# A change to a kernel

A Trainium2 kernel in raw Bass. Each change is traced through the code before it is run; then its result is given, and at the end why.

## The inputs

The reference program's inputs, by name, type and shape:

~~~text
x: float32 [2, 512, 128]
ctx_768: float32 [2, 32, 96]
L0_attn_W_attn: float32 [128, 384]
L0_attn_b_attn: float32 [384]
L0_attn_W_proj: float32 [128, 128]
L0_attn_b_proj: float32 [128]
L0_xattn_Wq: float32 [128, 1024]
L0_xattn_Wk: float32 [96, 1024]
L0_xattn_Wv: float32 [96, 1024]
L0_xattn_Wo: float32 [1024, 128]
L0_xattn_bo: float32 [128]
L0_ffn_router_w: float32 [8, 128]
L0_ffn_gate_w: float32 [8, 352, 128]
L0_ffn_up_w: float32 [8, 352, 128]
L0_ffn_down_w: float32 [8, 128, 352]
~~~

## The kernel

This version passes the check below. Parts that the changes do not touch are left out, as marked.

~~~python
from contextlib import ExitStack
import concourse.bass as bass
from concourse import mybir
F32 = mybir.dt.float32
BF16 = mybir.dt.bfloat16
I32 = mybir.dt.int32
ALU = mybir.AluOpType
ACT = mybir.ActivationFunctionType
AX = mybir.AxisListType
P = 128
B, T, D = 2, 512, 128
QT = T // P
NT = B * QT
H, DH = 16, 8
GH = 4
NG = B * H // GH
GPB = H // GH
SC = 9 * DH
MP = 2
SA = SC + MP
VW = 32
CT, CW = 32, 96
XH, XD = 16, 64
XC = XH * XD // P
XS = XH * CT
E, I = 8, 352
IC = 3
IR = I - 2 * P
PW = 2 * D + 1
RR = 32
STRIPS = P // RR
NU = (NT * P + E * (RR - 1)) // RR
NS = -(-NU // STRIPS)
READS = ((0, 1), (1, 3), (3, 6), (6, NS))
FILLS = 5
WARM_AGAIN = 3
WARM_LATER = 20
WARM = 12
YB = 4
EPS = 1e-5
LN3_LAG = 4
TA = 5
ROUND = float(1 << 23)
UNITS = 12
KU = 2 * QT
CONST_W = 3 * P + NS * STRIPS + E + NT
def max_units():
    units = []
    for qt in reversed(range(QT)):
        heads = {3: 1, 2: 1, 1: 2, 0: 2}[qt]
        units += [(qt, j, heads) for j in range(0, GH, heads)]
    return units
def decoder_layer(nc, x, ctx_t, w_attn, b_attn_qk, b_attn_v, w_proj, b_proj, wq_t, wk, wv, wo, bo,
                  router_t, gate_up, down, consts, out):
    units = max_units()
    assert len(units) == UNITS
    with ExitStack() as ctx:
        def sb(name, shape, dt=F32):
            return ctx.enter_context(nc.sbuf_tensor(name, shape, dt))
        def sem(name):
            return ctx.enter_context(nc.semaphore(name))
        q_parts_dram = nc.dram_tensor("q_parts_dram", (B, 3, DH, H, T), BF16, kind="Internal").ap()
        k_parts_dram = nc.dram_tensor("k_parts_dram", (B, 5, DH, H, T), BF16, kind="Internal").ap()
        routed_dram = nc.dram_tensor("routed_dram", (NS * P, PW), F32, kind="Internal").ap()
        cst = sb("cst", [P, CONST_W])
        ident = cst[:, 0:P]
        o0 = 3 * P
        unit_index = cst[:, o0:o0 + NS * STRIPS]
# ... lines 69 to 88 left out
        xn_t = sb("xn_t", [P, B, T])
        stat = sb("stat", [P, 3, NT, 6])
        mv = sb("mv", [P, 3, NT, 2])
        var_eps = sb("var_eps", [P, 2, NT])
# ... lines 93 to 129 left out
        a_sb = sb("a_sb", [P, B, XS])
        bm_sb = sb("bm_sb", [P, B, 4, D])
        attn_t = xn[:, 0:QT, :].rearrange("p t d -> p (t d)")
        xn2 = xn[:, QT:NT, :]
        xn2_t = xn_t
        xn3_t = sb("xn3_t", [P, P])
        x1 = sb("x1", [P, NT, D])
        xm = sb("xm", [P, 2, XH])
        xe = sb("xe", [P, 2, XS])
        xp = sb("xp", [P, 2, XS])
        xs_sum = sb("xs_sum", [P, 2, XH])
        xp_t = sb("xp_t", [P, 2, XS])
        row = sb("row", [P, NT, PW])
        xn3, x2 = row[:, :, 0:D], row[:, :, D:2 * D]
        row_token = row[:, :, 2 * D].bitcast(I32)
        logit_max = sb("logit_max", [P, NT])
# ... lines 146 to 153 left out
        shift = sb("shift", [P, E])
        beyond = sb("beyond", [P, NT - TA, E])
        slot_e = sb("slot_e", [P, NT, E])
        slot_f = sb("slot_f", [P, NT])
# ... lines 158 to 162 left out
        empty_row = sb("empty_row", [P, PW])
        routed_t = sb("routed_t", [P, 2, P])
        act_gate = sb("act_gate", [P, 2, I])
        hidden = sb("hidden", [P, 2, I])
        warm = sb("warm", [P, T], BF16)
        warm_act = sb("warm_act", [P, 1])
        ps = ctx.enter_context(nc.psum_tensor("ps", [P, 8, T], F32))
        names = """x0_in x1_in warm_ready ln1_sums w_attn_in bias_in const_in ctx_in wkv_in wqo_in proj_in xbias_in
            router_in experts_in const_ready ones_ready dve_chain pool_chain ln1_stats rstd1
            xn_ready xn_tr xn_t_ready qk_mm v_mm v_ready full_ready hi_ready rest_ready mid_ready
            low_ready parts_out0 parts_out1 stack0_first stack0_in stack1_first stack1_in ones_in
            kt_mm kt_read vt_mm vt_read kv_blk_zero a_mm a_read bm_mm bm_read unit_ready unit_read
            mparts_ready m_tr m_t_ready m_rows_even m_rows_odd st_ready exp_done masked pv_done
            o_copied o_tr attn_ready attn_tr attn_t_ready x1_mm x1_ready ln2_stats xn2_ready xn2_tr
            xn2_t_ready xs_mm ln2_sums ln3_sums xmax_ready xsum_ready xsub_ready xexp_done
            xinv_ready xp_ready xp_tr xp_t_ready x2_mm x2_ready ln3_stats xn3_ready xn3_tr
            xn3_t_ready logits_mm chosen_ready counts_mm slot_ready experts_known zero_ready
            zero_out scattered routed_in0 routed_in1 routed_in2 routed_in3 routed_tr routed_t_ready
            gate_mm up_mm silu_done hidden_ready hidden_tr hidden_t_ready y_mm y_ready out_done0
            out_done1 out_done2 out_done3 units_counted beyond_found old_slots beyond_chosen
            shift_known units_placed unit_batch_known bm_ready rstd2 rstd3 vg_ready xb_ready
            gate_up_copied down_copied last_down_copied""".split()
        s = {n: sem(n) for n in names}
        block = ctx.enter_context(nc.Block())
        def bank(n):
            return ps[:, n, :]
        def logits(lo, hi):
            return bank(5 if lo < TA else 1)[:, lo * E:hi * E]
        S_BANK = (0, 1)
        ST_BANK = (2, 4)
        O_BANK = 6
        MISC = 7
        PREP_BANK = (0, 6)
        def tile_offsets(engine, which, n, most):
            registers = [engine.alloc_register(f"offset{which}_{n}_{j}") for j in range(STRIPS)]
            engine.load(registers, unit_expert[0:1, which, STRIPS * n:STRIPS * (n + 1)])
            return [engine.snap(reg, donate=True, min_val=0, max_val=most) for reg in registers]
        @block.sync
        def _(sp):
            sp.dma_start(x_sb[:, 0:QT, :], x[0].rearrange("(t p) d -> p t d", p=P)).then_inc(s["x0_in"], 16)
            sp.dma_start(cst[:], consts).then_inc(s["const_in"], 16)
            sp.dma_start(w_attn_sb[:], w_attn).then_inc(s["w_attn_in"], 16)
            sp.dma_start(x_sb[:, QT:NT, :], x[1].rearrange("(t p) d -> p t d", p=P)).then_inc(s["x1_in"], 16)
            sp.dma_start(ctx_sb[:], ctx_t).then_inc(s["ctx_in"], 16)
            sp.dma_start(wk_sb, wk).then_inc(s["wkv_in"], 16)
            sp.dma_start(wv_sb, wv).then_inc(s["wkv_in"], 16)
            sp.dma_start(wq_sb, wq_t.rearrange("(c p) d -> p c d", p=P)).then_inc(s["wqo_in"], 16)
            sp.dma_start(wo_sb, wo.rearrange("(c p) d -> p c d", p=P)).then_inc(s["wqo_in"], 16)
            def max_rows(i):
                sp.wait_ge(s["m_t_ready"], i + 1)
                for c in range(MP):
                    sp.dma_start(qs[SC + c:SC + c + 1, GH * i:GH * (i + 1), :],
                                 m_t[GH * c:GH * (c + 1), :]).then_inc(s["m_rows_odd" if i % 2 else "m_rows_even"], 16)
            for b in range(B):
                out_sem = s[f"parts_out{b}"]
                for p, ready in enumerate(("hi_ready", "mid_ready", "low_ready")):
                    for w, dst in ((0, q_parts_dram), (1, k_parts_dram)):
                        sp.wait_ge(s[ready], 2 * b + w + 1)
                        if w == 1 and p < 2:
                            sp.dma_start(dst[b, p:p + 4:3].rearrange("c d h t -> (d h) c t"),
                                         part[:, w, p, b, :].unsqueeze(1).to_broadcast([P, 2, T])).then_inc(out_sem, 16)
                        else:
                            sp.dma_start(dst[b, p], part[:, w, p, b, :]).then_inc(out_sem, 16)
                sp.wait_ge(out_sem, 16 * 6)
# ... lines 227 to 254 left out
        def _(act):
            def copy(dst, src):
                return nc.scalar.activation(dst, src, ACT.Copy)
            act.dma_start(b_qk_sb[:], b_attn_qk).then_inc(s["bias_in"], 16)
            act.dma_start(b_v_sb[:], b_attn_v.partition_broadcast(P)).then_inc(s["bias_in"], 16)
            act.wait_ge(s["warm_ready"], 1)
            nc.scalar.activation(warm_act[:], warm[:, 0:1], ACT.Exp)
            def transposed(b):
                act.wait_ge(s["xn_tr"], b + 1)
                copy(xn_t[:, b, :], bank(b)).then_inc(s["xn_t_ready"], 1)
            def qk_parts(b):
                act.wait_ge(s["bias_in"], 32)
                for w in range(2):
                    n = 2 * b + w
                    act.wait_ge(s["qk_mm"], n + 1)
                    nc.scalar.activation(full[:, w, b, :], bank(2 + w), ACT.Identity,
                                         bias=b_qk_sb[:, w:w + 1]).then_inc(s["full_ready"], 1)
                    nc.scalar.activation(part[:, w, 0, b, :], bank(2 + w), ACT.Identity,
                                         bias=b_qk_sb[:, w:w + 1]).then_inc(s["hi_ready"], 1)
                for w in range(2):
                    act.wait_ge(s["rest_ready"], 2 * b + w + 1)
                    copy(part[:, w, 1, b, :], rest[:, w, b, :]).then_inc(s["mid_ready"], 1)
            def context(w, product, read, blk):
                act.wait_ge(s["kv_blk_zero"], 2)
                act.wait_ge(s[product], 1)
                for half in range(2):
                    rows = slice(64 * half, 64 * half + 64)
                    copy(blk[rows, :, :, half, :], ps[rows, 4 + w, :].rearrange("p (c b j) -> p c b j", c=XC, b=B))\
                        .then_inc(s[read], 1)
            transposed(0)
# ... lines 285 to 296 left out
            for n in range(2):
                act.wait_ge(s["a_mm"], n + 1)
                copy(a_sb[:, :, n * 256:(n + 1) * 256].rearrange("p b (c j) -> p b c j", c=4),
                     ps[:, 2 + n, :].rearrange("p (c b j) -> p b c j", c=4, b=B)).then_inc(s["a_read"], 1)
            def o_copy(i):
                act.wait_ge(s["pv_done"], QT * (i + 1))
                if i >= 1:
                    act.wait_ge(s["o_tr"], i)
                copy(o_sb[:, :], bank(O_BANK)).then_inc(s["o_copied"], 1)
            def m_copy(i):
                act.wait_ge(s["m_tr"], i + 1)
                if i >= 1:
                    act.wait_ge(s["m_rows_even" if i % 2 else "m_rows_odd"], 16 * MP * ((i - 1) // 2 + 1))
                copy(m_t[:, :], bank(MISC)[0:MP * GH, 0:T // 2].bitcast(BF16)).then_inc(s["m_t_ready"], 1)
            def exps(i, kt):
                for pair in range(2):
                    u = KU * i + 2 * kt + pair
                    act.wait_ge(s["st_ready"], u + 1)
                    if i >= 1:
                        act.wait_ge(s["pv_done"], QT * (i - 1) + kt + 1)
                    bk = ST_BANK[pair]
                    nc.scalar.activation(probs[:, kt, 2 * pair:2 * pair + 2, kt * P:T],
                                         ps[:, bk:bk + 2, kt * P:T], ACT.Exp,
                                         scale=float(DH) ** -0.5).then_inc(s["exp_done"], 1)
            m_copy(0)
            act.wait_ge(s["bm_mm"], 1)
            copy(bm_sb[:].rearrange("p b c d -> p (b c d)"),
                 ps[:, 4:6, :].rearrange("p a n -> p (a n)")).then_inc(s["bm_read"], 1)
            for i in range(NG):
                exps(i, 0)
                if i >= 1:
                    o_copy(i - 1)
                if i + 1 < NG:
                    m_copy(i + 1)
                for kt in range(1, QT):
                    exps(i, kt)
            o_copy(NG - 1)
            def norm3(t):
                act.wait_ge(s["rstd3"], t + 1)
                nc.scalar.activation(xn3[:, t, :], x2[:, t, :], ACT.Identity, scale=rstd3[:, t:t + 1],
                                     bias=shift3[:, t:t + 1]).then_inc(s["xn3_ready"], 1)
            def st_d(t):
                act.wait_ge(s["xsub_ready"], t + 1)
                nc.scalar.activation(xe[:, t % 2, :], xe[:, t % 2, :], ACT.Exp,
                                     scale=float(XD) ** -0.5).then_inc(s["xexp_done"], 1)
            def st_e(t):
                act.wait_ge(s["xp_tr"], t + 1)
                if t >= 2:
                    act.wait_ge(s["x2_mm"], t - 1)
                copy(xp_t[:, t % 2, :], bank(4)).then_inc(s["xp_t_ready"], 1)
            def st_f(t):
                act.wait_ge(s["xn3_tr"], t + 1)
                if t >= 1:
                    act.wait_ge(s["logits_mm"], t)
                copy(xn3_t[:], bank(2)[:, 0:P]).then_inc(s["xn3_t_ready"], 1)
            for step in range(2, NT + 5):
                late = step >= NT + 2
                for fn, lag in ((st_d, 2), (st_e, 3), (norm3, 5), (st_f, 5)) if late else \
                        ((st_d, 2), (norm3, 5), (st_e, 3), (st_f, 5)):
                    if 0 <= step - lag < NT:
                        fn(step - lag)
                if step == 2:
                    act.wait_ge(s["attn_tr"], 2)
                    act.wait_ge(s["x1_mm"], 1)
                    copy(attn_t[:], bank(PREP_BANK[1])).then_inc(s["attn_t_ready"], 1)
                if step == QT:
                    act.wait_ge(s["xn2_tr"], 2)
                    copy(xn2_t[:, 1, :], bank(PREP_BANK[1])).then_inc(s["xn2_t_ready"], 1)
            def mx_a(n):
                act.wait_ge(s["routed_tr"], n + 1)
                if n >= 2:
                    act.wait_ge(s["up_mm"], n - 1)
                copy(routed_t[:, n % 2, :], bank(0)[:, 0:P]).then_inc(s["routed_t_ready"], 1)
            def mx_b(n):
                act.wait_ge(s["gate_mm"], n + 1)
                if n >= 2:
                    act.wait_ge(s["hidden_ready"], n - 1)
                nc.scalar.activation(act_gate[:, n % 2, :], bank(1 + n % 2)[:, 0:I], ACT.Silu)\
                    .then_inc(s["silu_done"], 1)
            def mx_c(n):
                act.wait_ge(s["hidden_tr"], n + 1)
                if n >= 2:
                    act.wait_ge(s["y_mm"], n - 1)
                copy(hidden_t[:, n % 2, 0:2, :], bank(5)[:, 0:2 * P].rearrange("p (c q) -> p c q", c=2))
                copy(hidden_t[0:IR, n % 2, 2, :], bank(5)[0:IR, 2 * P:3 * P]).then_inc(s["hidden_t_ready"], 1)
            def copy_down(n):
                if n >= 2:
                    act.wait_ge(s["y_mm"], n - 1)
                offs = tile_offsets(act, 1, n, (E - 1) * IC * D)
                for j, off in list(enumerate(offs))[1:STRIPS - 1]:
                    copy(down_unit[:, n % 2, j - 1, :], down_sb[:, bass.ds(off, IC * D)])\
                        .then_inc(s["down_copied"], 1)
            nc.scalar.activation(warm_act[:], warm[:, 0:1], ACT.Silu)
# ... lines 390 to 393 left out
            for step in range(NS + 4):
                for fn, lag in ((mx_a, 0), (mx_b, 1), (mx_c, 2)):
                    if 0 <= step - lag < NS:
                        fn(step - lag)
                if 2 <= step - 2 < NS:
                    copy_down(step - 2)
        @block.gpsimd
        def _(pool):
# ... lines 402 to 408 left out
            def link(ins):
                chain[0] += 1
                ins.then_inc(s["pool_chain"], 1)
                pool.wait_ge(s["pool_chain"], chain[0])
            def inv_std(ln, b):
                pool.wait_ge(s[f"ln{ln + 1}_stats"], QT * (b + 1))
                tiles = slice(b * QT, (b + 1) * QT)
                link(nc.gpsimd.tensor_scalar(var_eps[:, ln, tiles], mv[:, ln, tiles, 1], EPS, None, ALU.add))
                nc.gpsimd.tensor_tensor(rstd[:, ln, tiles], var_eps[:, ln, tiles], neg_half[:, tiles], ALU.pow)\
                    .then_inc(s[f"rstd{ln + 1}"], 1)
# ... lines 419 to 426 left out
            pool.wait_ge(s["xbias_in"], 32)
            nc.gpsimd.tensor_tensor(xb[:], x_sb[:], b_proj_sb[:, :].unsqueeze(1).to_broadcast([P, NT, D]), ALU.add)\
                .then_inc(s["xb_ready"], 1)
            pool.wait_ge(s["bm_read"], 1)
            first_head = bm_sb[0:CT, :, 0, :]
            nc.gpsimd.tensor_tensor(first_head, first_head, bo_sb[0:CT, :].unsqueeze(1).to_broadcast([CT, B, D]),
                                    ALU.add).then_inc(s["bm_ready"], 1)
            pool.wait_ge(s["v_ready"], B)
            for i in range(NG):
# ... lines 436 to 449 left out
            def inv_std3(t):
                pool.wait_ge(s["ln3_stats"], t + 1)
                link(nc.gpsimd.tensor_scalar(var3[:, t:t + 1], mv[:, 2, t, 1:2], EPS, None, ALU.add))
                nc.gpsimd.tensor_scalar(neg_mean[:, t:t + 1], mv[:, 2, t, 0:1], -1.0, None, ALU.mult)
                link(nc.gpsimd.tensor_tensor(rstd3[:, t:t + 1], var3[:, t:t + 1], neg_half[:, 0:1], ALU.pow))
                nc.gpsimd.tensor_tensor(shift3[:, t:t + 1], neg_mean[:, t:t + 1], rstd3[:, t:t + 1], ALU.mult)\
                    .then_inc(s["rstd3"], 1)
            def probabilities(t):
                pool.wait_ge(s["xinv_ready"], t + 1)
                if t >= 2:
                    pool.wait_ge(s["xp_tr"], t - 1)
                nc.gpsimd.tensor_tensor(xp[:, t % 2, :].rearrange("p (h j) -> p h j", h=XH),
                                        xe[:, t % 2, :].rearrange("p (h j) -> p h j", h=XH),
                                        xs_sum[:, t % 2, :].unsqueeze(2).to_broadcast([P, XH, CT]), ALU.mult)\
                    .then_inc(s["xp_ready"], 1)
# ... lines 465 to 472 left out
            for t in range(NT):
                pool.wait_ge(s["xn3_ready"], t + 1)
                pool.wait_ge(s["x2_ready"], t + 1)
                pool.wait_ge(s["slot_ready"], 1 if t < TA else 2)
                nc.gpsimd.indirect_dma_start(routed_dram, bass.IndirectOffsetOnAxis(ap=slot[:, t:t + 1], axis=0),
                                             row[:, t, :], None).then_inc(s["scattered"], 16)
# ... lines 479 to 488 left out
        def _(dve):
            chain = [0]
            def link(ins):
                chain[0] += 1
                ins.then_inc(s["dve_chain"], 1)
                dve.wait_ge(s["dve_chain"], chain[0])
            v = nc.vector
            for b in range(B):
                dve.wait_ge(s[f"x{b}_in"], 16)
                for t in range(b * QT, (b + 1) * QT):
                    v.bn_stats(stat[:, 0, t, :], x_sb[:, t, :]).then_inc(s["ln1_sums"], 1)
                for t in range(b * QT, (b + 1) * QT):
                    dve.wait_ge(s["ln1_sums"], t + 1)
                    v.bn_aggr(mv[:, 0, t, :], stat[:, 0, t, :]).then_inc(s["ln1_stats"], 1)
                if b == 0:
                    v.memset(ones_bf[:], 1.0)
# ... lines 505 to 515 left out
            for b in range(B):
# ... lines 517 to 530 left out
                v.tensor_tensor(v_sb[:, b * QT:(b + 1) * QT, :, :].rearrange("p t h d -> p t (h d)"),
                                ps[:, 6 + b, :].rearrange("p (t n) -> p t n", t=QT),
                                b_v_sb[:, :].unsqueeze(1).to_broadcast([P, QT, D]), ALU.add)\
                    .then_inc(s["v_ready"], 1)
            def maxima(i, lo, hi):
                if lo == 0 and i >= 2:
                    dve.wait_ge(s["mparts_ready"], i - 1)
                for u in range(lo, hi):
                    qt, j, heads = units[u]
                    dve.wait_ge(s["unit_ready"], UNITS * i + u + 1)
                    w = (qt + 1) * P
                    v.tensor_reduce(mx[:, i % 2, qt, j:j + heads],
                                    bank(S_BANK[u % 2])[:, 0:heads * w].rearrange("p (h k) -> p h k", h=heads),
                                    AX.X, ALU.max).then_inc(s["unit_read"], 1)
            def max_parts(i):
                dve.wait_ge(s["unit_read"], UNITS * (i + 1))
                if i >= 1:
                    dve.wait_ge(s["m_tr"], i)
                hi, low = mparts[:, :, 0, :], mparts[:, :, 1, :]
                link(v.tensor_scalar(hi, mx[:, i % 2], -1.0, None, ALU.mult))
                v.scalar_tensor_tensor(out=low, in0=mx[:, i % 2], scalar=-1.0, in1=hi, op0=ALU.mult,
                                       op1=ALU.subtract).then_inc(s["mparts_ready"], 1)
            def attn_out(i):
                dve.wait_ge(s["o_tr"], i + 1)
                o = bank(MISC).rearrange("p (t h w) -> p t h w", t=QT, h=GH)
                link(v.reciprocal(den[:], o[:, :, :, DH]))
                b, g = i // GPB, i % GPB
                v.tensor_tensor(attn[:, b * QT:(b + 1) * QT, GH * g:GH * (g + 1), :], o[:, :, :, 0:DH],
                                den[:].unsqueeze(3).to_broadcast([P, QT, GH, DH]), ALU.mult)\
                    .then_inc(s["attn_ready"], 1)
# ... lines 561 to 563 left out
            def x1_add(b):
                dve.wait_ge(s["x1_mm"], b + 1)
                dve.wait_ge(s["xb_ready"], 1)
                tiles = slice(b * QT, (b + 1) * QT)
                v.tensor_tensor(x1[:, tiles, :], bank(PREP_BANK[b] + 1).rearrange("p (t d) -> p t d", t=QT),
                                xb[:, tiles, :], ALU.add).then_inc(s["x1_ready"], 1)
            def ln2_sums(b):
                dve.wait_ge(s["x1_ready"], b + 1)
                for t in range(b * QT, (b + 1) * QT):
                    v.bn_stats(stat[:, 1, t, :], x1[:, t, :]).then_inc(s["ln2_sums"], 1)
            def ln2_stats(b):
                for t in range(b * QT, (b + 1) * QT):
                    dve.wait_ge(s["ln2_sums"], t + 1)
                    v.bn_aggr(mv[:, 1, t, :], stat[:, 1, t, :]).then_inc(s["ln2_stats"], 1)
            def norm2(b):
                dve.wait_ge(s["rstd2"], b + 1)
                dve.wait_ge(s["ln2_stats"], QT * (b + 1))
                if b >= 1:
                    dve.wait_ge(s["xn2_tr"], b)
                for t in range(b * QT, (b + 1) * QT):
                    v.tensor_scalar(xn2[:, t % QT, :], x1[:, t, :], mv[:, 1, t, 0:1], rstd[:, 1, t:t + 1],
                                    ALU.subtract, ALU.mult).then_inc(s["xn2_ready"], 1)
            for i in range(NG):
# ... lines 587 to 596 left out
                if i + 2 < NG:
                    maxima(i + 2, 6, UNITS)
                    max_parts(i + 2)
                if i == NG - 2:
                    x1_add(0)
                    ln2_sums(0)
                    ln2_stats(0)
                    norm2(0)
            def heads(ap):
                return ap.rearrange("p (h j) -> p h j", h=XH)
            def over_keys(ap):
                return ap.unsqueeze(2).to_broadcast([P, XH, CT])
            def xmax(t):
                dve.wait_ge(s["xs_mm"], t + 1)
                v.tensor_reduce(xm[:, t % 2, :], heads(bank(t % 2)), AX.X, ALU.max).then_inc(s["xmax_ready"], 1)
            def xsub(t):
                dve.wait_ge(s["xmax_ready"], t + 1)
                if t >= 2:
                    dve.wait_ge(s["xp_ready"], t - 1)
                v.tensor_tensor(heads(xe[:, t % 2, :]), heads(bank(t % 2)), over_keys(xm[:, t % 2, :]),
                                ALU.subtract).then_inc(s["xsub_ready"], 1)
            def xsum(t):
                dve.wait_ge(s["xexp_done"], t + 1)
                v.tensor_reduce(xs_sum[:, t % 2, :], heads(xe[:, t % 2, :]), AX.X, ALU.add).then_inc(s["xsum_ready"], 1)
            def xinv(t):
                dve.wait_ge(s["xsum_ready"], t + 1)
                v.reciprocal(xs_sum[:, t % 2, :], xs_sum[:, t % 2, :]).then_inc(s["xinv_ready"], 1)
            def x2_add(t):
                dve.wait_ge(s["x2_mm"], t + 1)
                v.tensor_tensor(x2[:, t, :], bank(3)[:, 0:P], x1[:, t, :], ALU.add).then_inc(s["x2_ready"], 1)
            def ln3_sums(t):
                dve.wait_ge(s["x2_ready"], t + 1)
                v.bn_stats(stat[:, 2, t, :], x2[:, t, :]).then_inc(s["ln3_sums"], 1)
            def ln3_stats(t):
                dve.wait_ge(s["ln3_sums"], t + 1)
                v.bn_aggr(mv[:, 2, t, :], stat[:, 2, t, :]).then_inc(s["ln3_stats"], 1)
            xmax(0)
            xsub(0)
            attn_out(NG - 1)
            def step_work(step):
                for fn, lag in ((xsub, 2), (xmax, 1), (xsum, 2), (x2_add, 4), (xinv, 2), (ln3_sums, 4), (ln3_stats, 4)):
                    if 0 <= step - lag < NT and (step, fn) != (2, xsub):
                        fn(step - lag)
                    if (step, fn) == (3, xmax):
                        x1_add(1)
                        ln2_sums(1)
                        ln2_stats(1)
                    if (step, fn) == (4, xmax):
                        norm2(1)
            def choose(batch, lo, hi):
                dve.wait_ge(s["logits_mm"], hi)
                n = hi - lo
                lg = logits(lo, hi).rearrange("p (t e) -> p t e", t=n)
                link(v.tensor_reduce(logit_max[:, lo:hi], lg, AX.X, ALU.max))
                if n <= 2:
                    for t in range(lo, hi):
                        ranked = v.scalar_tensor_tensor(out=first[:, t], in0=lg[:, t - lo], scalar=logit_max[:, t:t + 1],
                                                        in1=first_rank, op0=ALU.is_equal, op1=ALU.mult)
                    link(ranked)
                else:
                    link(v.tensor_tensor(first[:, lo:hi], lg, logit_max[:, lo:hi].unsqueeze(2).to_broadcast([P, n, E]),
                                         ALU.is_equal))
                    link(v.tensor_tensor(first[:, lo:hi], first[:, lo:hi],
                                         first_rank.unsqueeze(1).to_broadcast([P, n, E]), ALU.mult))
                link(v.tensor_reduce(first_max[:, lo:hi], first[:, lo:hi], AX.X, ALU.max))
                v.tensor_tensor(chosen_bf[:, lo:hi], first[:, lo:hi],
                                first_max[:, lo:hi].unsqueeze(2).to_broadcast([P, n, E]), ALU.is_equal)\
                    .then_inc(s["chosen_ready"], 1)
            def counted(batch, n):
                c = bank(6 + batch)
                return c[:, 0:E], c[:, E:E + n * E].rearrange("p (t e) -> p t e", t=n)
            def over_t(ap, n):
                return ap.unsqueeze(1).to_broadcast([P, n, E])
            def slots_first():
                dve.wait_ge(s["counts_mm"], 1)
                dve.wait_ge(s["chosen_ready"], 1)
                count, rank = counted(0, TA)
                link(v.tensor_scalar(units_so_far[:, 0], count, (RR - 1) / (2.0 * RR), ROUND, ALU.add, ALU.add))
                link(v.tensor_scalar(units_new[:, 0], units_so_far[:, 0], ROUND, None, ALU.subtract))
                link(v.tensor_tensor_scan(units_end[:, 1:1 + E], units_new[:, 0], zeros_e[:], 0.0, ALU.add, ALU.add))
                start = units_end[:, 0:E]
                link(v.scalar_tensor_tensor(out=slot_e[:, 0:TA], in0=over_t(start, TA), scalar=float(RR), in1=rank,
                                            op0=ALU.mult, op1=ALU.add))
                link(v.tensor_tensor(slot_e[:, 0:TA], slot_e[:, 0:TA], chosen_bf[:, 0:TA], ALU.mult))
                link(v.tensor_reduce(slot_f[:, 0:TA], slot_e[:, 0:TA], AX.X, ALU.add))
                v.tensor_copy(slot[:, 0:TA], slot_f[:, 0:TA]).then_inc(s["slot_ready"], 1)
                link(v.tensor_tensor(old_end[:], start, units_new[:, 0], ALU.add))
            def slots_second():
                n = NT - TA
                dve.wait_ge(s["counts_mm"], 2)
                dve.wait_ge(s["chosen_ready"], 2)
                count, rank = counted(1, n)
                old_start, start = units_end[:, 0:E], units_end[:, E:2 * E]
                tiles = slice(TA, NT)
                v.tensor_scalar(units_so_far[:, 1], count, (RR - 1) / (2.0 * RR), ROUND, ALU.add, ALU.add)\
                    .then_inc(s["units_counted"], 1)
                v.scalar_tensor_tensor(out=beyond[:], in0=over_t(units_new[:, 0], n), scalar=float(RR), in1=rank,
# ... lines 694 to 696 left out
                v.tensor_tensor_scan(units_end[:, 1 + E:1 + 2 * E], units_new[:, 1], zeros_e[:], units_end[:, E:E + 1],
                                     ALU.add, ALU.add).then_inc(s["units_placed"], 1)
                v.scalar_tensor_tensor(out=slot_e[:, tiles], in0=over_t(old_start, n), scalar=float(RR), in1=rank,
                                       op0=ALU.mult, op1=ALU.add).then_inc(s["old_slots"], 1)
                dve.wait_ge(s["beyond_found"], 1)
                v.tensor_tensor(beyond[:], beyond[:], chosen_bf[:, tiles], ALU.mult).then_inc(s["beyond_chosen"], 1)
# ... lines 703 to 708 left out
                link(v.scalar_tensor_tensor(out=beyond[:], in0=beyond[:], scalar=float(RR), in1=over_t(shift[:], n),
                                            op0=ALU.mult, op1=ALU.mult))
                link(v.tensor_tensor(slot_e[:, tiles], slot_e[:, tiles], beyond[:], ALU.add))
                link(v.tensor_reduce(slot_f[:, tiles], slot_e[:, tiles], AX.X, ALU.add))
                v.tensor_copy(slot[:, tiles], slot_f[:, tiles]).then_inc(s["slot_ready"], 1)
            for step in range(2, NT + LN3_LAG):
# ... lines 715 to 734 left out
            def mx_b(n):
                dve.wait_ge(s["silu_done"], n + 1)
                dve.wait_ge(s["up_mm"], n + 1)
                if n >= 2:
                    dve.wait_ge(s["hidden_tr"], n - 1)
                v.tensor_tensor(hidden[:, n % 2, :], bank(3 + n % 2)[:, 0:I], act_gate[:, n % 2, :], ALU.mult)\
                    .then_inc(s["hidden_ready"], 1)
            def mx_d(n):
                dve.wait_ge(s["y_mm"], n + 1)
                for c, (n0, _) in enumerate(READS):
                    if n == n0:
                        dve.wait_ge(s[f"routed_in{c}"], 16)
                if n >= YB:
                    dve.wait_ge(s[f"out_done{n % YB}"], 16 * (n // YB))
                v.tensor_tensor(y_sb[:, n % YB, :], bank(6 + n % 2)[:, 0:D], routed[:, n, D:2 * D], ALU.add)\
                    .then_inc(s["y_ready"], 1)
            def copy_last_down(n):
                if n >= 2:
                    dve.wait_ge(s["y_mm"], n - 1)
                j = STRIPS - 1
                off = dve.value_load(unit_expert[0:1, 1, STRIPS * n + j:STRIPS * n + j + 1],
                                     min_val=0, max_val=(E - 1) * IC * D)
                v.tensor_copy(down_unit[:, n % 2, j - 1, :], down_sb[:, bass.ds(off, IC * D)])\
                    .then_inc(s["last_down_copied"], 1)
            def copy_gate_up(n):
                if n >= 2:
                    dve.wait_ge(s["up_mm"], n - 1)
                offs = tile_offsets(dve, 0, n, (E - 1) * 2 * I)
                for j, off in list(enumerate(offs))[1:]:
                    v.tensor_copy(gate_up_unit[:, n % 2, j - 1, :], gate_up_sb[:, bass.ds(off, 2 * I)])\
                        .then_inc(s["gate_up_copied"], 1)
# ... lines 766 to 780 left out
        def _(pe):
            def mm(o, lhs, rhs, start=True, stop=True):
                return nc.tensor.matmul(o, lhs, rhs, start=start, stop=stop)
            pe.wait_ge(s["warm_ready"], 1)
# ... lines 785 to 787 left out
            def transpose_input(b):
                for t in range(QT):
                    n = b * QT + t
                    pe.wait_ge(s["xn_ready"], n + 1)
                    last = nc.tensor.transpose(bank(b)[:, t * P:(t + 1) * P], xn[:, n, :], ident)
                last.then_inc(s["xn_tr"], 1)
            def qkv(b):
                pe.wait_ge(s["w_attn_in"], 16)
                pe.wait_ge(s["xn_t_ready"], b + 1)
                for w in range(2):
                    if b >= 1:
                        pe.wait_ge(s["hi_ready"], w + 1)
                    mm(bank(2 + w), w_attn_sb[:, w * D:(w + 1) * D], xn_t[:, b, :]).then_inc(s["qk_mm"], 1)
                for t in range(QT):
                    last = mm(bank(6 + b)[:, t * D:(t + 1) * D], xn_t[:, b, t * P:(t + 1) * P],
                              w_attn_sb[:, 2 * D:3 * D])
                last.then_inc(s["v_mm"], 1)
            def context(w, name, wt):
                for c in range(XC):
                    last = mm(bank(4 + w)[:, c * B * CT:(c + 1) * B * CT], wt[:, c * P:(c + 1) * P], ctx_sb[:])
                last.then_inc(s[name], 1)
# ... lines 809 to 818 left out
            def fold_a(c):
                if c == 0:
                    pe.wait_ge(s["wqo_in"], 32)
                    pe.wait_ge(s["kt_read"], 2)
                    pe.wait_ge(s["hi_ready"], 2 * B)
                last = mm(bank(2 + c // 4)[:, (c % 4) * P:(c % 4 + 1) * P], wq_sb[:, c, :],
                          k_blk[:, c].rearrange("p b h j -> p (b h j)"))
                if c % 4 == 3:
                    last.then_inc(s["a_mm"], 1)
            def fold_b(c):
                if c == 0:
                    pe.wait_ge(s["vt_read"], 2)
                rows = slice(64 * (c % 2), 64 * (c % 2) + 64)
                for b in range(B):
                    last = mm(ps[rows, 4 + b, (c // 2) * D:(c // 2 + 1) * D],
                              v_blk[:, c, b].rearrange("p h j -> p (h j)"), wo_sb[:, c, :])
                if c == XC - 1:
                    last.then_inc(s["bm_mm"], 1)
            def scores(i, lo, hi):
                for u in range(lo, hi):
                    qt, j0, heads = units[u]
# ... lines 840 to 849 left out
            def max_transposes(i):
                pe.wait_ge(s["mparts_ready"], i + 1)
                if i >= 3:
                    pe.wait_ge(s["attn_ready"], i - 2)
                for qt in range(QT):
                    last = nc.tensor.transpose(bank(MISC)[0:MP * GH, qt * P // 2:(qt + 1) * P // 2].bitcast(BF16),
                                               mparts[:, qt].rearrange("p c h -> p (c h)"), ident_bf)
                last.then_inc(s["m_tr"], 1)
            def scores_t(i, kt, pair):
                if kt == 0 and pair == 0:
                    pe.wait_ge(s["m_rows_odd" if i % 2 else "m_rows_even"], 16 * MP * (i // 2 + 1))
                u = KU * i + 2 * kt + pair
                if u >= 2:
# ... lines 863 to 870 left out
            def weighted(i, kt):
                pe.wait_ge(s["masked"], KU * i + 2 * kt + 2)
                pe.wait_ge(s["vg_ready"], QT * i + kt + 1)
                if kt == 0 and i >= 1:
                    pe.wait_ge(s["o_copied"], i)
                for j in range(GH):
                    last = mm(ps[VW * j:VW * (j + 1), O_BANK, kt * P:T], vg[:, kt, j, :], probs[:, kt, j, kt * P:T],
                              start=(kt == 0), stop=(kt == QT - 1))
                last.then_inc(s["pv_done"], 1)
            def o_transposes(i):
                pe.wait_ge(s["o_copied"], i + 1)
                pe.wait_ge(s["m_t_ready"], min(i + 3, NG))
                if i >= 1:
                    pe.wait_ge(s["attn_ready"], i)
                for qt in range(QT):
                    last = nc.tensor.transpose(bank(MISC)[:, qt * P:(qt + 1) * P], o_sb[:, qt * P:(qt + 1) * P], ident)
                last.then_inc(s["o_tr"], 1)
# ... lines 888 to 902 left out
            def attn_transposes(b):
                pe.wait_ge(s["attn_ready"], GPB * (b + 1))
                if b == 0:
                    pe.wait_ge(s["unit_read"], UNITS * NG)
                for t in range(QT):
                    last = nc.tensor.transpose(bank(PREP_BANK[b])[:, t * P:(t + 1) * P],
                                               attn[:, b * QT + t].rearrange("p h d -> p (h d)"), ident)
                last.then_inc(s["attn_tr"], 1)
            def project(b):
                pe.wait_ge(s["proj_in"], 16)
                pe.wait_ge(s["attn_t_ready"], b + 1)
                for t in range(QT):
                    last = mm(bank(PREP_BANK[b] + 1)[:, t * P:(t + 1) * P], attn_t[:, t * P:(t + 1) * P], w_proj_sb[:])
                last.then_inc(s["x1_mm"], 1)
            def xn2_transposes(b):
                for t in range(QT):
                    pe.wait_ge(s["xn2_ready"], b * QT + t + 1)
                    last = nc.tensor.transpose(bank(PREP_BANK[b])[:, t * P:(t + 1) * P], xn2[:, t, :], ident)
                last.then_inc(s["xn2_tr"], 1)
            def cross_scores(t):
                pe.wait_ge(s["xn2_t_ready"], t // QT + 1)
                if t >= 2:
                    pe.wait_ge(s["xsub_ready"], t - 1)
                mm(bank(t % 2), xn2_t[:, t // QT, (t % QT) * P:(t % QT + 1) * P], a_sb[:, t // QT, :])\
                    .then_inc(s["xs_mm"], 1)
            for i in range(NG):
# ... lines 929 to 942 left out
                    if kt == 0 and i + 1 < NG:
                        max_transposes(i + 1)
                    if kt == 1 and i >= 1:
                        o_transposes(i - 1)
                    if i + 2 < NG:
                        scores(i + 2, 3 * kt + 2, 3 * kt + 3)
                    if (i, kt) == (NG - 2, 0):
                        attn_transposes(0)
                    if (i, kt) == (NG - 2, 1):
                        project(0)
                    if (i, kt) == (NG - 1, 0):
                        xn2_transposes(0)
                    if (i, kt) == (NG - 1, 2):
                        cross_scores(0)
            cross_scores(1)
            weighted(NG - 1, QT - 1)
            o_transposes(NG - 1)
            attn_transposes(1)
            pe.wait_ge(s["exp_done"], KU * NG)
            def st_e(t):
                pe.wait_ge(s["xp_ready"], t + 1)
                if t >= 1:
                    pe.wait_ge(s["xp_t_ready"], t)
                for c in range(4):
                    last = nc.tensor.transpose(bank(4)[:, c * P:(c + 1) * P], xp[:, t % 2, c * P:(c + 1) * P], ident)
                last.then_inc(s["xp_tr"], 1)
            def st_e2(t):
                pe.wait_ge(s["xp_t_ready"], t + 1)
                if t == 0:
                    pe.wait_ge(s["bm_ready"], 1)
                if t >= 1:
                    pe.wait_ge(s["x2_ready"], t)
                for c in range(4):
                    last = mm(bank(3)[:, 0:D], xp_t[:, t % 2, c * P:(c + 1) * P], bm_sb[:, t // QT, c, :],
                              start=(c == 0), stop=(c == 3))
                last.then_inc(s["x2_mm"], 1)
            def st_f(t):
                pe.wait_ge(s["xn3_ready"], t + 1)
                if t >= 1:
                    pe.wait_ge(s["xn3_t_ready"], t)
                nc.tensor.transpose(bank(2)[:, 0:P], xn3[:, t, :], ident).then_inc(s["xn3_tr"], 1)
            def st_f2(t):
                pe.wait_ge(s["xn3_t_ready"], t + 1)
                if t == 0:
                    pe.wait_ge(s["router_in"], 16)
                if t == TA:
                    pe.wait_ge(s["xsub_ready"], NT)
                mm(logits(t, t + 1), xn3_t[:], router_sb[:]).then_inc(s["logits_mm"], 1)
            def counts(batch, lo, hi):
                o = bank(6 + batch)
                if batch == 0:
                    pe.wait_ge(s["xn2_t_ready"], B)
                    pe.wait_ge(s["x1_ready"], B)
                started = []
                def add(place, lhs, t, stop=False):
                    started.append(1)
                    return mm(o[:, place * E:(place + 1) * E], lhs, chosen_bf[:, t, :], start=len(started) == 1, stop=stop)
                for t in range(lo):
                    add(0, unit_share[:], t)
                    for k in range(hi - lo):
                        add(1 + k, ones_bf[:], t)
                pe.wait_ge(s["chosen_ready"], batch + 1)
                for t in range(lo, hi):
                    add(0, unit_share[:], t)
                for t in range(lo, hi):
                    for before in range(lo, t):
                        add(1 + t - lo, ones_bf[:], before)
                    last = add(1 + t - lo, before_bf, t, stop=t == hi - 1)
                last.then_inc(s["counts_mm"], 1)
            for step in range(2, NT + 5):
                late = step >= NT + 2
                for fn, lag in ((st_e, 3), (st_e2, 3), (st_f, 5), (st_f2, 5)) if late else \
                        ((st_e, 3), (cross_scores, 0), (st_f, 5), (st_e2, 3), (st_f2, 5)):
                    if 0 <= step - lag < NT and (step, fn) != (QT, cross_scores):
                        fn(step - lag)
                    if (step, fn) == (TA + 5, st_f2):
                        counts(0, 0, TA)
                    if (step, fn) == (2, cross_scores):
                        project(1)
                    if (step, fn) == (QT, st_e):
                        xn2_transposes(1)
                    if (step, fn) == (QT, st_e2):
                        cross_scores(QT)
            counts(1, TA, NT)
            pe.wait_ge(s["experts_in"], 32)
            pe.wait_ge(s["experts_known"], 2)
            first_gate_up = {}
            def find_gate_up(n):
                first_gate_up[n] = pe.value_load(unit_expert[0:1, 0, STRIPS * n:STRIPS * n + 1],
                                                 min_val=0, max_val=(E - 1) * 2 * I)
            find_gate_up(0)
            for _ in range(WARM_LATER):
                mm(bank(0), warm[:, 0:P], warm[:])
            def mx_a(n):
                for c, (n0, _) in enumerate(READS):
                    if n == n0:
                        pe.wait_ge(s[f"routed_in{c}"], 16)
                if n >= 1:
                    pe.wait_ge(s["routed_t_ready"], n)
                nc.tensor.transpose(bank(0)[:, 0:P], routed[:, n, 0:D], ident).then_inc(s["routed_tr"], 1)
            def mx_b(n):
                off = first_gate_up[n]
                pe.wait_ge(s["routed_t_ready"], n + 1)
                pe.wait_ge(s["gate_up_copied"], (STRIPS - 1) * (n + 1))
                for start, base, name, free in ((0, 1, "gate_mm", "silu_done"), (I, 3, "up_mm", "hidden_ready")):
                    if n >= 2:
                        pe.wait_ge(s[free], n - 1)
                    mm(bank(base + n % 2)[0:RR, 0:I], routed_t[:, n % 2, 0:RR], gate_up_sb[:, bass.ds(off + start, I)])
                    for j in range(1, STRIPS):
                        strip = slice(RR * j, RR * (j + 1))
                        last = mm(bank(base + n % 2)[strip, 0:I], routed_t[:, n % 2, strip],
                                  gate_up_unit[:, n % 2, j - 1, start:start + I])
                    last.then_inc(s[name], 1)
            def mx_c(n):
                pe.wait_ge(s["hidden_ready"], n + 1)
                if n >= 1:
                    pe.wait_ge(s["hidden_t_ready"], n)
                nc.tensor.transpose(bank(5)[:, 0:P], hidden[:, n % 2, 0:P], ident)
                nc.tensor.transpose(bank(5)[:, P:2 * P], hidden[:, n % 2, P:2 * P], ident)
                nc.tensor.transpose(bank(5)[0:IR, 2 * P:3 * P], hidden[:, n % 2, 2 * P:I], ident)\
                    .then_inc(s["hidden_tr"], 1)
            def mx_d(n):
# ... lines 1065 to 1071 left out
                for c, rows in enumerate((P, P, IR)):
                    ends = dict(start=(c == 0), stop=(c == IC - 1))
                    mm(bank(6 + n % 2)[0:RR, 0:D], hidden_t[0:rows, n % 2, c, 0:RR],
                       down_sb[0:rows, bass.ds(off + c * D, D)], **ends)
                    for j in range(1, STRIPS):
                        strip = slice(RR * j, RR * (j + 1))
                        last = mm(bank(6 + n % 2)[strip, 0:D], hidden_t[0:rows, n % 2, c, strip],
                                  down_unit[0:rows, n % 2, j - 1, c * D:(c + 1) * D], **ends)
                last.then_inc(s["y_mm"], 1)
            for step in range(NS + 3):
                if 1 <= step < NS:
                    find_gate_up(step)
                for fn, lag in ((mx_a, 0), (mx_b, 1), (mx_c, 2), (mx_d, 3)):
                    if 0 <= step - lag < NS:
                        fn(step - lag)
def kernel(**inputs):
    import numpy as _np
# ... lines 1089 to 1128 left out
    for name, v in arrays.items():
        v = _np.ascontiguousarray(v)
        feed[f"in_{name}"] = v
        args[name] = nc.dram_tensor(f"in_{name}", v.shape, _mybir.dt.from_np(v.dtype), kind="ExternalInput").ap()
    out = nc.dram_tensor("out_0", (B, T, D), F32, kind="ExternalOutput").ap()
# ... lines 1134 to 1137 left out
~~~

## The check

Each version is built for the chip and then run in the instruction-level simulator with its race detector on. The run must end, and the outputs must be finite and agree with the reference within bounds. A version can fail by a data race, a semaphore race, a deadlock, NaN or inf, wrong values, a read of memory that it has not written, or a refusal by the build. The simulator fills memory that was never written with NaN and refuses most reads of bytes that still belong to an earlier tile.

## Change 1, to the kernel above

~~~diff
--- before.py
+++ after.py
@@ -187,11 +187,13 @@
         def bank(n):
             return ps[:, n, :]
         def logits(lo, hi):
-            return bank(5 if lo < TA else 1)[:, lo * E:hi * E]
+            return bank(7 if lo < TA else 1)[:, lo * E:hi * E]
         S_BANK = (0, 1)
         ST_BANK = (2, 4)
         O_BANK = 6
         MISC = 7
+        def x2_ps(t):
+            return bank(5 if t % 2 else 3)[:, 0:P]
         PREP_BANK = (0, 6)
         def tile_offsets(engine, which, n, most):
             registers = [engine.alloc_register(f"offset{which}_{n}_{j}") for j in range(STRIPS)]
@@ -331,8 +333,12 @@
                 for kt in range(1, QT):
                     exps(i, kt)
             o_copy(NG - 1)
+            def x2_copy(t):
+                act.wait_ge(s["x2_mm"], t + 1)
+                copy(x2[:, t, :], x2_ps(t)).then_inc(s["x2_ready"], 1)
             def norm3(t):
                 act.wait_ge(s["rstd3"], t + 1)
+                act.wait_ge(s["x2_ready"], t + 1)
                 nc.scalar.activation(xn3[:, t, :], x2[:, t, :], ACT.Identity, scale=rstd3[:, t:t + 1],
                                      bias=shift3[:, t:t + 1]).then_inc(s["xn3_ready"], 1)
             def st_d(t):
@@ -351,8 +357,8 @@
                 copy(xn3_t[:], bank(2)[:, 0:P]).then_inc(s["xn3_t_ready"], 1)
             for step in range(2, NT + 5):
                 late = step >= NT + 2
-                for fn, lag in ((st_d, 2), (st_e, 3), (norm3, 5), (st_f, 5)) if late else \
-                        ((st_d, 2), (norm3, 5), (st_e, 3), (st_f, 5)):
+                for fn, lag in ((st_d, 2), (st_e, 3), (x2_copy, 4), (norm3, 5), (st_f, 5)) if late else \
+                        ((st_d, 2), (x2_copy, 4), (norm3, 5), (st_e, 3), (st_f, 5)):
                     if 0 <= step - lag < NT:
                         fn(step - lag)
                 if step == 2:
@@ -621,12 +627,9 @@
             def xinv(t):
                 dve.wait_ge(s["xsum_ready"], t + 1)
                 v.reciprocal(xs_sum[:, t % 2, :], xs_sum[:, t % 2, :]).then_inc(s["xinv_ready"], 1)
-            def x2_add(t):
+            def ln3_sums(t):
                 dve.wait_ge(s["x2_mm"], t + 1)
-                v.tensor_tensor(x2[:, t, :], bank(3)[:, 0:P], x1[:, t, :], ALU.add).then_inc(s["x2_ready"], 1)
-            def ln3_sums(t):
-                dve.wait_ge(s["x2_ready"], t + 1)
-                v.bn_stats(stat[:, 2, t, :], x2[:, t, :]).then_inc(s["ln3_sums"], 1)
+                v.bn_stats(stat[:, 2, t, :], x2_ps(t)).then_inc(s["ln3_sums"], 1)
             def ln3_stats(t):
                 dve.wait_ge(s["ln3_sums"], t + 1)
                 v.bn_aggr(mv[:, 2, t, :], stat[:, 2, t, :]).then_inc(s["ln3_stats"], 1)
@@ -634,7 +637,7 @@
             xsub(0)
             attn_out(NG - 1)
             def step_work(step):
-                for fn, lag in ((xsub, 2), (xmax, 1), (xsum, 2), (x2_add, 4), (xinv, 2), (ln3_sums, 4), (ln3_stats, 4)):
+                for fn, lag in ((xsub, 2), (xmax, 1), (xsum, 2), (ln3_sums, 4), (xinv, 2), (ln3_stats, 4)):
                     if 0 <= step - lag < NT and (step, fn) != (2, xsub):
                         fn(step - lag)
                     if (step, fn) == (3, xmax):
@@ -967,14 +970,17 @@
                     last = nc.tensor.transpose(bank(4)[:, c * P:(c + 1) * P], xp[:, t % 2, c * P:(c + 1) * P], ident)
                 last.then_inc(s["xp_tr"], 1)
             def st_e2(t):
+                pe.wait_ge(s["x1_ready"], t // QT + 1)
+                if t >= 2:
+                    pe.wait_ge(s["x2_ready"], t - 1)
+                    pe.wait_ge(s["ln3_sums"], t - 1)
+                mm(x2_ps(t), ident, x1[:, t, :], start=True, stop=False)
                 pe.wait_ge(s["xp_t_ready"], t + 1)
                 if t == 0:
                     pe.wait_ge(s["bm_ready"], 1)
-                if t >= 1:
-                    pe.wait_ge(s["x2_ready"], t)
                 for c in range(4):
-                    last = mm(bank(3)[:, 0:D], xp_t[:, t % 2, c * P:(c + 1) * P], bm_sb[:, t // QT, c, :],
-                              start=(c == 0), stop=(c == 3))
+                    last = mm(x2_ps(t), xp_t[:, t % 2, c * P:(c + 1) * P], bm_sb[:, t // QT, c, :],
+                              start=False, stop=(c == 3))
                 last.then_inc(s["x2_mm"], 1)
             def st_f(t):
                 pe.wait_ge(s["xn3_ready"], t + 1)
@@ -985,6 +991,7 @@
                 pe.wait_ge(s["xn3_t_ready"], t + 1)
                 if t == 0:
                     pe.wait_ge(s["router_in"], 16)
+                    pe.wait_ge(s["x1_ready"], B)
                 if t == TA:
                     pe.wait_ge(s["xsub_ready"], NT)
                 mm(logits(t, t + 1), xn3_t[:], router_sb[:]).then_inc(s["logits_mm"], 1)
~~~

### Trace

1. The diff, in order.
- `logits` for lo < TA moves from bank 5 to bank 7.
- New `x2_ps(t)`: bank 3 for even t, bank 5 for odd t, columns 0:128.
- ACT gains `x2_copy(t)`: waits x2_mm, reads `x2_ps(t)`, writes `x2[:, t, :]`, increments x2_ready. `norm3` gains a wait on x2_ready.
- ACT's step lists gain `(x2_copy, 4)` before norm3.
- DVE loses `x2_add`. `ln3_sums` waits x2_mm and reads `x2_ps(t)` from PSUM. The DVE list is reordered to match.
- PE `st_e2` puts x1 into PSUM with an `ident` matmul (start=True) and adds four matmuls with start=False. Its waits become x1_ready, and x2_ready and ln3_sums at t-1.
- PE `st_f2(0)` gains x1_ready >= B.

2. Bank 7 as the logits bank. Its last tenants are the attention transposes read by `attn_out(NG - 1)`, then `project(1)`, which writes `bank(PREP_BANK[1] + 1)` = bank 7, read by `x1_add(1)`. Can logits(0) land before that read? `pe.wait_ge(s["x1_ready"], B)` waits for 2, and the second increment is on `x1_add(1)`. `attn_out(NG - 1)` precedes `attn_transposes(1)` through attn_ready. Both readers are done.

3. The next tenant of bank 7 is `counts(1, TA, NT)`, with `o = bank(6 + batch)`. It starts writing before its own chosen_ready wait for 2. Are logits 0..4 still needed then? `counts(0, 0, TA)` earlier on PE waited chosen_ready >= 1. `choose` increments that after linked reads of `lg`, both finished (n = 5 takes the linked branch). Logits 5..7 go to bank 1. No overlap.

4. Bank 5 for odd x2. The last earlier readers are the exps over `ps[:, bk:bk + 2]` with bk = 4; `pe.wait_ge(s["exp_done"], KU * NG)` precedes step 2. The later writer is the expert stage's `mx_c`, at bank 5. It follows counts(1), which needs chosen_ready 2, hence logits 7, xn3 7, x2_copy(7) and ln3_stats(7). Bank 3's later use in the expert stage is covered by the same chain.

5. Accumulation. The first matmul computes ident.T @ x1 = x1 with start=True; the other four have start=False, stop at c == 3. Could another PE instruction clear this bank's bits between them? The waits inside st_e2 do not admit another PE instruction, because the queue's matmuls keep program order. Banks 3 and 5 have no other open group among the printed lines. The sum equals the former `x2_add`.

6. Reuse. t = 0 and 1 use fresh banks. t = 2 waits x2_ready >= 1 and ln3_sums >= 1, meaning copy(0) and bn_stats(0) are complete, then overwrites bank 3. t = 7 waits 6 and 6, meaning t = 5 is done with bank 5. Both counters rise in t order from one engine each. x1 is covered: t = 0..3 need x1_ready 1, t = 4..7 need 2.

7. Can the added waits form a cycle? PE step 3: st_e2(0) needs x1_ready 1, from DVE at i = NG - 2. PE step 5: st_f2(0) needs 2; `x1_add(1)` runs in DVE step 3 after xmax(2), which needs cross_scores(2) of PE step 2. Middle, t = 3: PE step 6 needs x2_copy(1) (ACT step 5) and ln3_sums(1) (DVE step 5); these wait on st_e2(1) at PE step 4. Late, t = 7: PE step 10 needs copy(5) and sums(5), both in step 9. ACT's x2_copy(7) is in step 11, norm3(7) in step 12; DVE reaches step 11. No cycle among the printed lines.

8. Consumers of x2. norm3 waits `x2_ready, t + 1`; the Pool scatter waits xn3_ready and x2_ready; mx_d reads the residual only after the routed read. Every byte of `x2[:, t, :]` is written by `x2_copy(t)` first. ACT Copy and DVE bn_stats may read fp32 from PSUM; the ident and x1 operands are fp32 SBUF tensors.

9. Now the two readers themselves. ACT: `act.wait_ge(s["x2_mm"], t + 1)` then `copy(x2[:, t, :], x2_ps(t))`. DVE: `dve.wait_ge(s["x2_mm"], t + 1)` then `v.bn_stats(stat[:, 2, t, :], x2_ps(t))`. For t = 0 both are released by x2_mm = 1 and both read bank 3, partitions 0..127, columns 0..127. Does anything order them? x2_copy does not wait ln3_sums, and ln3_sums no longer waits x2_ready. PE's wait on both only joins them afterwards, two tiles later. norm3 is ordered after the statistics, but x2_copy precedes norm3. They are unordered for every t.

10. Is an unordered pair of reads harmless? In SBUF, for a ScalarE read beside a VectorE read, yes. In PSUM, the Trainium skill's PSUM page says two different engines must not touch one bank and quadrant at once, and that a ScalarE read beside a VectorE read raises the collision error and can return wrong data. Separate banks for odd and even t protect the PE write against a reader, but put both readers of one t on one bank.

11. Do other printed pairs have this shape? `m_copy` (ACT) and `attn_out` (DVE) share bank 7, but `o_transposes` waits m_t_ready and `max_transposes` waits attn_ready, so those reads are ordered. In the expert stage ACT reads banks 1 and 2 and DVE banks 3 and 4. The removed `x2_add` was the sole reader of bank 3.

12. Weighing. Values, bank reuse, waits and operand legality hold on the printed lines; lines 715 to 734, the rest of Pool and parts of mx_d and slots_second are not shown. One fault remains: ACT's copy and DVE's bn_stats of the same bank, first met at t = 0, with no order. The chip's rule forbids it; the remaining doubt is whether the detector counts read against read. The forecast is a PSUM bank conflict, reported as a race.

Verdict before the run: it fails with a data race (chance of passing: 40 in 100).

### Result

The version failed with a data race.

~~~text
PsumBankConflict: PSUM bank conflict (core 0): DVE READ(ps) and the earlier Activation READ(ps) both use PSUM bank 3, partitions 0-31, and nothing orders them: the earlier instruction is Activation instruction #115 and engine DVE is only synchronized with Activation instructions through #114.
Prior Instruction I-443 : ACT Activation wait:S[x2_mm]>=1 out=[dt.float32@row_set+128:[[2056, 128], [1, 128]]] in=[dt.float32@ps_set+1536:[[4096, 128], [1, 128]], 0, 1, 0] func=ActivationFunctionType.Copy  update:S[x2_ready]++1
Current Instruction I-1569 : DVE BNStats wait:S[x2_mm]>=1 out=[dt.float32@stat_set+96:[[144, 128], [1, 6]]] in=[dt.float32@ps_set+1536:[[4096, 128], [1, 128]]]  update:S[ln3_sums]++1
~~~

## Trying a fix

Step 9 found it: Prior I-443, Activation instruction #115, is `x2_copy(0)`; Current I-1569 is DVE's `ln3_sums(0)`. Both wait only for x2_mm >= 1 and read bank 3. `x2_copy` must wait for the statistics; they still come straight from PSUM.

~~~diff
--- before.py
+++ after.py
@@ -336,4 +336,5 @@
             def x2_copy(t):
                 act.wait_ge(s["x2_mm"], t + 1)
+                act.wait_ge(s["ln3_sums"], t + 1)
                 copy(x2[:, t, :], x2_ps(t)).then_inc(s["x2_ready"], 1)
             def norm3(t):
~~~

The wait puts each ACT read after the bn_stats on its bank, for both parities. The new risk is a cycle: x2_copy(t) at ACT step t + 4 needs DVE step t + 4, whose xsum(t + 2) needs st_d(t + 2), which precedes x2_copy(t) on ACT. The printed order closes no cycle. Left-out DVE lines 715 to 734 and a hidden second conflict or value fault remain the doubt. Chance of passing: 84 in 100.

The patched version passed the check.

The run confirms that the wait in `x2_copy` cures the fault and, on this schedule, closes no cycle, left-out DVE lines included; it was not run on a chip. It gives up the overlap of copy and statistics on one bank, which was the hazard, and it holds ACT's later instructions behind that wait. A wait on x2_ready in `ln3_sums` would order the two reads the other way round, copy first; no run tested it. The wait `s["ln3_sums"], t - 1` in `st_e2` is now implied by x2_ready.

## Why change 1 failed

Two engines on one PSUM bank and 32-partition quadrant must be ordered, read against read included. The rule is the Trainium skill's PSUM page's, which measured overlapping ScalarE and VectorE reads on trn2: a collision error and mostly wrong data. Before the change, `x2_add` alone read each tile's product, on VectorE; `norm3` and `ln3_sums` took x2 from SBUF.

The trace in hindsight. Step 9 decided it, and step 10 gave the right rule. Step 11 is false as written in "The removed `x2_add` was the sole reader of bank 3": the a_sb copy reads `ps[:, 2 + n, :]` (bank 3 at n = 1), `exps` reads banks 2 and 3, and VectorE's `mx_b` reads bank 3 in the expert stage. Step 11's "ACT reads banks 1 and 2 and DVE banks 3 and 4" also falls short: ACT reads 0 and 5 as well, DVE 6 and 7. The verdict does not depend on either. The first result settles step 12's doubt: the detector does count read against read. Step 7 rests on the left-out loop body that calls `step_work`; the first run stopped at the conflict, but the patched version, which keeps those waits and adds one, ran to the end.

To carry over. When a change lets a second engine read or write a PSUM bank and 32-partition quadrant that another engine uses, in the same columns or not, check that semaphores order the two accesses themselves, two reads included. A shared wait on the producing matmul, or a later join before the bank is reused, does not order two reads.
